# A change to a kernel

A Trainium2 kernel in raw Bass. Each change is traced through the code before it is run; then its result is given, and at the end why.

## The inputs

From the reference program:

~~~python
kernel_name = 'mk_lm_tower_d2_tok_ids256_r4_e459e1'
~~~

The reference program's inputs, by name, type and shape:

~~~text
x: int32 [8, 1024]
L0_tok_emb_table: float32 [256, 64]
L0_tok_W1: float32 [64, 128]
L0_tok_b1: float32 [64]
L0_tok_W2: float32 [64, 64]
L0_tok_b2: float32 [64]
L0_tok_gamma: float32 [64]
L0_tok_beta: float32 [64]
L0_attn_wq: float32 [512, 65]
L0_attn_wv: float32 [512, 65]
L0_attn_wk: float32 [8, 64]
L0_attn_fanout_w: float32 [64, 65]
L0_attn_a2a: int32 [255]
L0_ffn_W_gat: float32 [64, 16]
L0_ffn_att_src: float32 [4, 4]
L0_ffn_att_dst: float32 [4, 4]
L0_ffn_b_gat: float32 [16]
L0_ffn_ln_gamma: float32 [16]
L0_ffn_ln_beta: float32 [16]
L0_ffn_W1: float32 [4, 64, 128]
L0_ffn_b1: float32 [4, 128]
L0_ffn_W2: float32 [4, 128, 64]
L0_ffn_b2: float32 [4, 64]
L0_ffn_edge_index: int32 [2, 262144]
L1_attn_Wq: float32 [64, 64]
L1_attn_Wk: float32 [64, 64]
L1_attn_Wv: float32 [64, 64]
L1_ffn_router_w: float32 [8, 64]
L1_ffn_w1: float32 [8, 64, 64]
L1_ffn_b1: float32 [8, 64]
L1_ffn_w2: float32 [8, 64, 64]
L1_ffn_b2: float32 [8, 64]
~~~

## The kernel

This version passes the check below. Parts that the changes do not touch are left out, as marked.

~~~python
import concourse.bass as bass
from concourse import mybir
from concourse.alu_op_type import AluOpType as ALU
from contextlib import ExitStack
F32 = mybir.dt.float32
BF16 = mybir.dt.bfloat16
I32 = mybir.dt.int32
U8 = mybir.dt.uint8
F16 = mybir.dt.float16
ACT = mybir.ActivationFunctionType
AX = mybir.AxisListType
P = 128
BATCH, SEQ, D = 8, 1024, 64
NODES = BATCH * SEQ
TILES = NODES // P
EDGES = 262144
COLS = EDGES // P
KEY_BASE = 0x30000000
GH, GE = 4, 4
GF = GH * GE
ROW = GF + GH
OUT = ROW + GH
# ... lines 23 to 25 left out
class Stage(ExitStack):
# ... lines 27 to 32 left out
    def sb(self, name, shape, dt=F32):
        return self.enter_context(self.nc.sbuf_tensor(self.tag + name, shape, dt))
    def ps(self, name, shape, dt=F32):
        return self.enter_context(self.nc.psum_tensor(self.tag + name, shape, dt))
    def sem(self, name):
        s = self.enter_context(self.nc.semaphore(self.tag + name))
        self.used.append(s)
        return s
# ... lines 41 to 49 left out
class Done:
    def __init__(self, sem, base=0):
        self.sem, self.base, self.n = sem, base, 0
    def add(self, instruction, by=1):
        instruction.then_inc(self.sem, by)
        self.n += by
        return self.base + self.n
    def wait(self, engine):
        engine.wait_ge(self.sem, self.base + self.n)
# ... lines 59 to 84 left out
def load_all(engine, pairs, sem):
    for tile, array in pairs:
        engine.dma_start(tile, array).then_inc(sem, 16)
def on_every_partition(array, n):
    return array.rearrange("(o n) -> o n", o=1).to_broadcast([P, n])
class Norm:
    def __init__(self, nc, ctx, name, T, n):
# ... lines 92 to 94 left out
        self.std = ctx.sb(name + "_std", [P, T])
        self.inv = ctx.sb(name + "_inv", [P, T])
        self.var_ready = ctx.sem(name + "_var_ready")
# ... lines 98 to 118 stand in the diff
        self.nc.scalar.activation(self.std[:, :], self.var[:, :], ACT.Sqrt).then_inc(self.std_ready, 1)
def token_tables(nc, c, w, tab_h, tab_x, tab_xt):
    with Stage(nc, c) as ctx:
        sb = ctx.sb
        sem = ctx.sem
        emb_t, w1_t, b1 = sb("emb_t", [D, VOCAB]), sb("w1_t", [D, D]), sb("b1", [D, 1])
        w2_t, gamma, beta = sb("w2_t", [D + 1, D]), sb("gamma", [P, D]), sb("beta", [P, D])
        hid = sb("hid", [D + 1, VOCAB])
        centred, square = sb("centred", [P, 2, D]), sb("square", [P, 2, D])
        hid_ps = ctx.ps("hid_ps", [D, VOCAB])
        out_ps = ctx.ps("out_ps", [P, 2, D])
        xt_ps = ctx.ps("xt_ps", [D, VOCAB])
        loaded, hid_done, act_done, out_done, x_done, xt_done, step = map(
            sem, ("loaded", "hid_done", "act_done", "out_done", "x_done", "xt_done", "step"))
        n1, n2 = Norm(nc, ctx, "n1", 2, D), Norm(nc, ctx, "n2", 2, D)
        with nc.Block() as block:
# ... lines 135 to 140 left out
            def _(pe):
                pe.wait_ge(loaded, 16 * 6)
                nc.tensor.matmul(hid_ps[:, :], w1_t[:, :], emb_t[:, :], start=True, stop=True).then_inc(hid_done, 1)
# ... lines 144 to 178 left out
class WordTiles:
    HALF, BLOCKS, PAIRS = 64, VOCAB // 64, HEADS0 // 2
# ... lines 181 to 183 left out
        sb = s.sb
# ... lines 185 to 195 left out
    def sum_gaps(self, pe, first, last):
        nc, HALF = self.nc, self.HALF
        for n in range(first, last):
            row, u = divmod(n, HALF)
# ... lines 200 to 211 left out
    def make_gaps(self, act, first, last):
        for n in range(first, last):
            row, u = divmod(n, self.HALF)
# ... lines 215 to 218 left out
            self.nc.scalar.activation(self.gap[:, n % self.AHEAD], self.query[:, row // 4], ACT.Relu,
                                      bias=self.negkey[:, n:n + 1]).then_inc(self.gap_ready, 1)
def word_projections(nc, c, w, tab_xt, t):
    HALF, BLOCKS, PAIRS = t.HALF, t.BLOCKS, t.PAIRS
    with Stage(nc, c) as ctx:
        sb, ps, sem = ctx.sb, ctx.ps, ctx.sem
# ... lines 225 to 297 left out
def word_values(nc, c, w, tab_h, tab_x, t, words, chosen, chosen_table, plain_table):
    HALF, BLOCKS, PAIRS = t.HALF, t.BLOCKS, t.PAIRS
    with Stage(nc, c) as ctx:
        sb, ps, sem = ctx.sb, ctx.ps, ctx.sem
# ... lines 302 to 304 left out
        inv = sb("inv", [P, 2, HEADS0, BATCH])
# ... lines 306 to 417 left out
SPLITS, GROUPS, SLOTS = 3, 3, 6
# ... lines 419 to 427 left out
        sb = ctx.sb
# ... lines 429 to 537 left out
        hot_ready, picked, kept_ready, told, read = (
            ctx.sem(s) for s in ("hot_ready", "picked", "kept_ready", "told", "read"))
# ... lines 540 to 609 left out
def sort_edges(nc, c, edge_index, codes, sorted_keys, wt):
# ... lines 611 to 613 left out
    with Stage(nc, c) as ctx:
        sb = ctx.sb
# ... lines 616 to 628 left out
        with nc.Block() as block:
# ... lines 630 to 729 left out
            def _(act):
                for k in range(LAST - PHASES):
                    for i, tile in enumerate((rows[0], cols[0])):
                        wt.make_gaps(act, shares[2 * k + i], shares[2 * k + i + 1])
                        for n, q in enumerate(range(4)):
                            act.wait_ge(turned, 8 * k + 4 * i + n + 1)
                            nc.scalar.copy(tile[:, q * 4 * P:(q + 1) * 4 * P].rearrange("p (i n) -> p i n", i=4),
                                           turn_ps[q][:, :, :]).then_inc(evacuated, 1)
                wt.make_gaps(act, shares[-2], shares[-1])
# ... lines 739 to 745 stand in the diff
        previous, zero_fill = sb("previous", [P, 1]), sb("zero_fill", [P, COLS])
        node_i = sb("node_i", [P, TILES, P], I32)
        mine_i, mine = sb("mine_i", [P, TILES], I32), sb("mine", [P, TILES])
# ... lines 749 to 755 left out
        valid, total, after = sb("valid", [P, 1]), sb("total", [P, 1]), sb("after", [P, TILES])
# ... lines 757 to 759 left out
        names, filled, step, dst_ready, part_ready, shifted, kept, below_ready, matched, blocks_ready, start_ready, next_in = (
            ctx.sem(s) for s in ("names", "filled", "step", "dst_ready", "part_ready", "shifted", "kept", "below_ready", "matched",
                                 "blocks_ready", "start_ready", "next_in"))
        got_in = ctx.pool_sem("got_in")
        with nc.Block() as block:
            @block.gpsimd
            def _(pool):
                nc.gpsimd.iota(node_i[:, :, :], [[1, TILES], [TILES, P]], base=0, channel_multiplier=0)
                nc.gpsimd.iota(mine_i[:, :], [[1, TILES]], base=0, channel_multiplier=TILES).then_inc(names, 1)
                nc.gpsimd.memset(zero_fill[:, :], 0.0).then_inc(filled, 1)
                pool.wait_ge(blocks_ready, 1)
                pool.wait_ge(kept, 16)
                for t in range(TILES):
                    nc.gpsimd.indirect_dma_start(got[:, t], None, sorted_dst,
                                                 bass.IndirectOffsetOnAxis(ap=block_i[:, t:t + 1], axis=0)).then_inc(got_in, 16)
            @block.sync
            def _(sp):
                sp.wait_ge(dst_ready, 1)
                sp.dma_start(sorted_dst.rearrange("(p b) n -> p (b n)", p=P), dst[:, :]).then_inc(kept, 16)
                with nc.allow_non_contiguous_dma(reason="one column"):
                    sp.dma_start(previous[1:P, :], dst[0:P - 1, COLS - 1:COLS]).then_inc(shifted, 16)
                sp.wait_ge(part_ready, 1)
                sp.dma_start(earlier[1:P, :, :], part[0:P - 1, :, :]).then_inc(shifted, 16)
                sp.wait_ge(filled, 1)
                for q in range(GH):
                    sp.dma_start(start_rows.rearrange("(p c) o -> p (c o)", p=P)[:, q * COLS:(q + 1) * COLS],
                                 zero_fill[:, :]).then_inc(filled, 16)
# ... lines 787 to 793 stand in the diff
                pe.wait_ge(below_ready, 1)
                for t in range(TILES):
                    for k in range(2):
# ... lines 797 to 801 left out
            def _(dve):
# ... lines 803 to 838 left out
                for j in range(TILES // 16):
                    tiles = slice(16 * j, 16 * j + 16)
# ... lines 841 to 875 left out
        sb = ctx.sb
# ... lines 877 to 919 left out
def look_up(nc, c, words, chosen, chosen_table, plain_table, node_t):
    HALF = SEQ // 2
    with Stage(nc, c) as ctx:
        sb = ctx.sb
# ... lines 924 to 974 left out
    T4 = 4
# ... lines 976 to 1009 left out
EXPERTS = 8
T4 = 4
def norm_project(nc, c, h, x_t, weight, proj, add_back=False):
    with Stage(nc, c) as ctx:
        sb = ctx.sb
        n = 0 if proj is None else proj.shape[2]
        centred, square = sb("centred", [P, TILES, D]), sb("square", [P, TILES, D])
# ... lines 1017 to 1023 left out
        norm = Norm(nc, ctx, "norm", TILES, D)
# ... lines 1025 to 1089 left out
def experts(nc, c, x_t, gates, h, w1, b1, w2, b2):
    E = gates.shape[2]
    width = E * D // 4
    with Stage(nc, c) as ctx:
        sb = ctx.sb
        w1_sb, b1_sb = sb("w1_sb", [P, 4, P]), sb("b1_sb", [P, 4])
        w2_sb, b2_sb = sb("w2_sb", [P, 4, width]), sb("b2_sb", [P, E, D])
        hid = sb("hid", [P, 2, 4, T4, P])
        y, mix = sb("y", [P, 4, E, D]), sb("mix", [P, 4, D])
        hid_ps = [ctx.ps(f"hid_ps{j}", [P, T4, P]) for j in range(4)]
        y_ps = [ctx.ps(f"y_ps{j}", [P, E, D]) for j in range(2)]
        loaded, hid_done, hid_read, y_done, y_read, go, scaled, summed, stored, padded = (
            ctx.sem(s) for s in
            ("loaded", "hid_done", "hid_read", "y_done", "y_read", "go", "scaled", "summed", "stored", "padded"))
        N = 2 * T4
        LOOPS = TILES // T4 // 2
        with nc.Block() as block:
# ... lines 1107 to 1111 left out
            def _(pe):
                def up(number, first, e):
                    pe.wait_ge(hid_read, number * 4 + (e + 1))
                    pe.sem_inc(go, 1)
                    nc.tensor.matmul(hid_ps[e][:, :, :], w1_sb[:, e], x_t[:, bass.ds(first, T4)], start=True,
                                     stop=True).then_inc(hid_done, 1)
# ... lines 1118 to 1148 left out
            def _(dve):
                def add_bias(i, k):
                    dve.wait_ge(y_done, i * N + (k + 1))
                    dve.wait_ge(summed, i * N + (k + 1))
                    nc.vector.tensor_tensor(y[:, k % 4], y_ps[k % 2][:, :, :], b2_sb[:, :, :], ALU.add).then_inc(y_read, 1)
                def add_up(i, k):
                    dve.wait_ge(scaled, i * N + (k + 1))
                    dve.wait_ge(stored, i * N + (k + 1))
                    nc.vector.tensor_reduce(mix[:, k % 4], y[:, k % 4].rearrange("p e d -> p d e"), AX.X, ALU.add).then_inc(summed, 1)
                nc.vector.memset(w1_sb[D:P, :, :], 0.0).then_inc(padded, 1)
                nc.vector.memset(x_t[D:P, :, :], 0.0).then_inc(padded, 1)
                dve.sem_inc(summed, 4)
# ... lines 1161 to 1168 left out
            def _(pool):
                def scale(i, k):
                    pool.wait_ge(y_read, i * N + (k + 3))
                    nc.gpsimd.tensor_tensor(y[:, k % 4], y[:, k % 4], gates[:, bass.ds(i * N + k, 1)].squeeze(1).unsqueeze(2).to_broadcast([P, E, D]),
                                            ALU.mult).then_inc(scaled, 1)
                def store(i, k):
                    tile = bass.ds(i * N + k, 1)
                    pool.wait_ge(summed, i * N + (k + 5))
                    nc.gpsimd.tensor_tensor(h[:, tile].squeeze(1), h[:, tile].squeeze(1), mix[:, k % 4], ALU.add).then_inc(stored, 1)
                pool.sem_inc(stored, 4)
                with pool.Fori(0, LOOPS) as i:
                    for k in range(N + 2):
                        if k < N:
# ... lines 1182 to 1188 stand in the diff
        done.add(nc.vector.memset(rank[:, :, e:e + 1], 0.0))
        if e:
            done.add(nc.vector.tensor_tensor(rank[:, :, 0:e], score[:, :, 0:e], mine.to_broadcast([P, TILES, e]), ALU.is_ge))
# ... lines 1192 to 1197 stand in the diff
    done.add(nc.vector.tensor_scalar(rank[:, :, :], gates[:, :, :], 2.0, None, ALU.is_lt))
    done.add(nc.vector.tensor_reduce(top[:, :], score[:, :, :], AX.X, ALU.max))
# ... lines 1200 to 1205 stand in the diff
    done.add(nc.vector.tensor_reduce(top[:, :], gates[:, :, :], AX.X, ALU.add))
    done.wait(dve)
    done.add(nc.vector.reciprocal(top[:, :], top[:, :]))
    done.wait(dve)
    done.add(nc.vector.tensor_tensor(gates[:, :, :], gates[:, :, :], top[:, :].unsqueeze(2).to_broadcast([P, TILES, E]), ALU.mult))
    done.wait(dve)
def send_nodes(nc, c, w, proj, own_score, start_i, start_rows):
    with Stage(nc, c) as ctx:
        sb = ctx.sb
# ... lines 1215 to 1218 left out
        with nc.Block() as block:
# ... lines 1220 to 1223 left out
            def _(dve):
# ... lines 1225 to 1229 left out
                nc.vector.tensor_reduce(own[:, :, :], tmp[:, 0].rearrange("p t (h e) -> p t h e", h=GH), AX.X, ALU.add).then_inc(ready, 1)
                nc.vector.tensor_reduce(heads[:, :, :], tmp[:, 1].rearrange("p t (h e) -> p t h e", h=GH), AX.X, ALU.add).then_inc(ready, 1)
# ... lines 1232 to 1242 left out
def spread_heads(nc, c, start_rows, not_first, has_none, dst_term):
    with Stage(nc, c) as ctx:
        sb = ctx.sb
# ... lines 1246 to 1250 left out
        back_ps = ctx.ps("back_ps", [P, GH])
        loaded, step, pair_ready, turned, carried, back = (
# ... lines 1253 to 1287 left out
def kind_table(nc, c, w, chosen_table, plain_table, table):
    N = KINDS_HI
    with Stage(nc, c) as ctx:
        sb = ctx.sb
        gat_w = sb("gat_w", [D, GF])
        feats, square, x = sb("feats", [P, N, D]), sb("square", [P, N, D]), sb("x", [P, N, D])
        x_t, rest = sb("x_t", [D, N * P]), sb("rest", [P, N, GF])
# ... lines 1295 to 1298 left out
        norm = Norm(nc, ctx, "norm", N, D)
# ... lines 1300 to 1344 left out
        sb = ctx.sb
# ... lines 1346 to 1381 left out
EB = 128
# ... lines 1383 to 1385 left out
def aggregate(nc, c, w, code_row, masks, table, not_first, minus_low, dst_term, slot_rows, last_rows):
    with Stage(nc, c) as ctx:
        sb = ctx.sb
# ... lines 1389 to 1395 left out
        score = sb("score", [P, GH, EB])
        peak = sb("peak", [P, 2, GH, EB + 1])
        ex, weight = sb("ex", [P, 2, GH, EB]), sb("weight", [P, 2, GH, EB])
# ... lines 1399 to 1403 left out
        loaded, hot_ready, looked_up, slots_taken, taken, multiplied, step, ask, told, rows_ready, setup = (
            ctx.sem(s) for s in
            ("loaded", "hot_ready", "looked_up", "slots_taken", "taken", "multiplied", "step", "ask", "told", "rows_ready", "setup"))
        with nc.Block() as block:
# ... lines 1408 to 1452 left out
            def _(dve):
# ... lines 1454 to 1477 left out
                def edge_step(b, n, done):
# ... lines 1479 to 1512 left out
                    else:
# ... lines 1514 to 1520 left out
                        if n == 7:
                            assert done.n == STEPS_B, done.n
                            done.wait(dve)
                            dve.sem_inc(rows_ready, 1)
# ... lines 1525 to 1528 left out
                for g in range(COL_GROUPS + PER_BLOCK):
# ... lines 1530 to 1532 left out
                    if n == 0:
                        done = Done(step, b * STEPS_B)
                    if b >= 0:
                        edge_step(b, n, done)
# ... lines 1537 to 1558 stand in the diff
        peak = sb("peak", [P, TILES, GH])
# ... lines 1560 to 1566 stand in the diff
            sem, ("loaded", "step", "part_ready", "turned", "lines_ready", "ask", "told", "turned_back", "back_ready"))
        hot_ready, hot_turned, hot_free, hot_t_ready, found, found_read, go = map(
            sem, ("hot_ready", "hot_turned", "hot_free", "hot_t_ready", "found", "found_read", "go"))
        mine_in = ctx.pool_sem("mine_in")
        norm = Norm(nc, ctx, "norm", TILES, GF)
# ... lines 1572 to 1577 stand in the diff
            def _(pool):
# ... lines 1579 to 1584 stand in the diff
                for k in range(3):
                    last = nc.tensor.transpose(part_ps[:, k], part[:, k], c.ident[:, :])
                last.then_inc(turned, 1)
                pe.wait_ge(lines_ready, 1)
                nc.tensor.transpose(back_ps[:, 0], open_max[:, 1:P + 1], c.ident[0:ROW, 0:ROW])
                nc.tensor.transpose(back_ps[:, 1], open_sum[:, :], c.ident[0:ROW, 0:ROW]).then_inc(turned_back, 1)
                pe.wait_ge(back_ready, 1)
                pe.sem_inc(hot_free, 2)
                with pe.Fori(0, TILES // N8 // 2) as i:
                    for half in range(2):
                        pe.wait_ge(hot_ready, 2 * i + (half + 1))
                        for k in range(N8):
                            last = nc.tensor.transpose(hot_ps[half][:, k], one_hot[:, half, k], c.ident_b[:, :])
                        last.then_inc(hot_turned, 1)
                        pe.wait_ge(hot_t_ready, 2 * i + (half + 1))
                        pe.sem_inc(hot_free, 1)
                        pe.wait_ge(found_read, 2 * i + (half + 1))
                        pe.sem_inc(go, 1)
                        for k in range(N8):
# ... lines 1604 to 1609 stand in the diff
                nc.scalar.activation(fac[:, :, :], fac[:, :, :], ACT.Exp).then_inc(told, 1)
                act.sem_inc(found_read, 2)
# ... lines 1612 to 1636 stand in the diff
                done.wait(dve)
                done.add(v.tensor_tensor_scan(open_max[:, 1:P + 1], low[:, :], line[:, 0], -LOW, ALU.add, ALU.max))
                done.wait(dve)
                done.add(v.tensor_tensor(fac[:, 0], open_max[:, 0:P], open_max[:, 1:P + 1], ALU.subtract))
                done.add(v.tensor_tensor(fac[:, 1], line[:, 0], open_max[:, 1:P + 1], ALU.subtract))
                done.wait(dve)
                v.tensor_scalar(fac[:, 0], fac[:, 0], 0.0, None, ALU.min).then_inc(ask, 1)
                dve.wait_ge(told, 1)
                done.add(v.tensor_tensor(fac[:, 0], fac[:, 0], line[:, 2], ALU.mult))
                done.add(v.tensor_tensor(fac[:, 1], fac[:, 1], line[:, 1], ALU.mult))
# ... lines 1647 to 1653 stand in the diff
                for out in (first_part, last_part):
                    done.add(v.tensor_scalar_add(out[:, :], out[:, :], ROUND))
                done.wait(dve)
# ... lines 1657 to 1665 left out
                done.add(v.tensor_scalar(empty[:, :], carry[:, :], float(P), -LOW, ALU.is_ge, ALU.mult))
                with dve.Fori(0, TILES // N8 // 2) as i:
                    for half in range(2):
                        dve.wait_ge(hot_free, 2 * i + (half + 1))
                        v.tensor_tensor(one_hot[:, half], carry[:, bass.ds(i * (2 * N8) + half * N8, N8)].unsqueeze(2).to_broadcast([P, N8, P]),
                                        c.iota_b[:, :].unsqueeze(1).to_broadcast([P, N8, P]), ALU.is_equal).then_inc(hot_ready, 1)
# ... lines 1672 to 1728 stand in the diff
        sb = ctx.sb
        rank, top, sx = sb("rank", [P, TILES, E]), sb("top", [P, TILES]), sb("sx", [P, 2, TILES, E])
        step, ask, told = (ctx.sem(s) for s in ("step", "ask", "told"))
        with nc.Block() as block:
            @block.vector
            def _(dve):
                top_two(nc, dve, Done(step), logits, gates, rank, top, sx[:, 0], sx[:, 1], ask, told, 1)
            @block.scalar
            def _(act):
                act.wait_ge(ask, 1)
                nc.scalar.activation(sx[:, 1], sx[:, 0], ACT.Exp).then_inc(told, 1)
def project_columns(nc, c, w, x_t, q, k, v):
    KT = SEQ // P
    WIDE = SEQ // TILES
    with Stage(nc, c) as ctx:
# ... lines 1744 to 1746 left out
        with nc.Block() as block:
# ... lines 1748 to 1751 left out
            def _(act):
                with act.Fori(0, BATCH // 2) as i:
                    for half in range(2):
                        act.wait_ge(in_read, i * 10 + (half * 5 + 1))
                        nc.scalar.copy(x[:, half].rearrange("d (p t) -> d t p", t=TILES),
                                       x_t[:, :, bass.ds(i * (2 * WIDE) + half * WIDE, WIDE)]).then_inc(x_ready, 1)
# ... lines 1758 to 1786 left out
def column_attention(nc, c, q, k, v, out_t):
    KT = SEQ // P
    MASK = -1e10
    with Stage(nc, c) as ctx:
        sb = ctx.sb
        sem = ctx.sem
# ... lines 1793 to 1804 left out
        with nc.Block() as block:
# ... lines 1806 to 1818 left out
            def _(act):
                def exponentials(s, m):
                    act.wait_ge(peak_ready, s * KT + (m + 1))
                    nc.scalar.activation(e[:, m, 0:width(m)], s_ps[m % 3][:, 0:width(m)], ACT.Exp, scale=D ** -0.5,
                                         bias=peak[:, m:m + 1], accum_out=total[:, m:m + 1]).then_inc(exp_done, 1)
# ... lines 1824 to 1835 left out
            def _(pe):
                pe.sem_inc(o_read, 1)
                pe.sem_inc(exp_done, 2)
                def scores(s, m):
                    pe.wait_ge(key_ready, s * KT + (m + 1))
                    before = {0: 2, 1: 2}.get(m, 3)
# ... lines 1842 to 1848 left out
                def mix(s, m):
# ... lines 1850 to 1904 left out
        def sb(name, shape, dt=F32):
            return whole.enter_context(nc.sbuf_tensor(name, shape, dt))
# ... lines 1907 to 1912 left out
def move(nc, c, target, source):
    with Stage(nc, c) as ctx, nc.Block() as block:
        moved = ctx.sem("moved")
        @block.sync
        def _(sp):
            sp.dma_start(target, source).then_inc(moved, 16)
            sp.wait_ge(moved, 16)
def build_tower(nc, w, out):
# ... lines 1921 to 1927 stand in the diff
        c = Constants(nc, whole)
        h = whole.enter_context(nc.sbuf_tensor("h", [P, TILES, D], F32))
        make_constants(nc, c)
        with Stage(nc, c) as s:
            gates = s.sb("gates", [P, TILES, GE])
            start_i, end_i = s.sb("start_i", [P, TILES], I32), s.sb("end_i", [P, TILES], I32)
            no_edges = s.sb("no_edges", [P, TILES])
            has_none, last_rows = s.sb("has_none", [P, 1]), s.sb("last_rows", [P, OUT])
            not_first, minus_low = s.sb("not_first", [P, COLS], BF16), s.sb("minus_low", [P, COLS], BF16)
            masks = s.sb("masks", [P, SLOTS, COLS], U8)
            table = s.sb("table", [P, SPLITS, GROUPS, SLOTS, GF], BF16)
            proj, own_score = s.sb("proj", [P, TILES, GF]), s.sb("own_score", [P, TILES, GH])
            with Stage(nc, c) as t:
# ... lines 1941 to 1945 left out
                with Stage(nc, c) as u:
                    wt = WordTiles(nc, u)
                    word_projections(nc, c, w, tab_xt, wt)
                    with Stage(nc, c) as v:
                        sorted_keys = v.sb("sorted_keys", [P, COLS])
                        with Stage(nc, c) as z:
                            codes = z.sb("codes", [P, COLS])
# ... lines 1953 to 1959 stand in the diff
                with Stage(nc, c) as u:
                    node_t = u.sb("node_t", [D, NODES])
                    look_up(nc, c, words, chosen, chosen_table, plain_table, node_t)
                    to_nodes(nc, c, node_t[:, :], h, False)
# ... lines 1964 to 1979 stand in the diff
            norm_project(nc, c, h, x_t, None, None)
            with Stage(nc, c) as t:
                q, k = t.sb("q", [D, NODES]), t.sb("k", [D, NODES])
                v = t.sb("v", [P, BATCH, SEQ // P, D])
                project_columns(nc, c, w, x_t, q, k, v)
                column_attention(nc, c, q, k, v, out_t)
            to_nodes(nc, c, out_t[:, :], h, True)
        with Stage(nc, c) as s:
            x_t, gates = s.sb("x_t", [P, TILES, P]), s.sb("gates", [P, TILES, EXPERTS])
# ... lines 1989 to 2047 left out
~~~

## The check

Each version is built for the chip and then run in the instruction-level simulator with its race detector on. The run must end, and the outputs must be finite and agree with the reference within bounds. A version can fail by a data race, a semaphore race, a deadlock, NaN or inf, wrong values, a read of memory that it has not written, or a refusal by the build. The simulator fills memory that was never written with NaN and refuses most reads of bytes that still belong to an earlier tile. The race detector takes semaphore waits and drains, with what follows from them, as order. Queue order serves between TensorE's matmuls and transposes, except in the row-tile case below; on another engine it does not order a compute instruction's write after an earlier compute instruction's read, whatever the distance. It also counts as data races, when nothing orders them, two engines on one PSUM bank and 32-partition quadrant, reads included; two matmuls from different row tiles of one tiling mode into one bank and quadrant; and two Pool instructions in which different Q7 cores both read or both write the same 16 partitions, the cores being counted from each operand's start partition. A wait on an engine's compute instruction covers its earlier compute instructions. Most reads of SBUF or PSUM bytes last written under another tensor's name are refused, padding included.

## Change 1, to the kernel above

~~~diff
--- before.py
+++ after.py
@@ -98,21 +98,28 @@
         self.std_ready = ctx.sem(name + "_std_ready")
     def wide(self, stat):
         return stat[:, :].unsqueeze(2).to_broadcast([P, self.T, self.n])
-    def centre(self, dve, done, x, centred, square):
+    def centre(self, dve, done, x, centred, square, between=lambda: None):
         v = self.nc.vector
         done.add(v.tensor_reduce(self.mean[:, :], x, AX.X, ALU.add))
+        between()
         done.wait(dve)
         done.add(v.tensor_scalar_mul(self.mean[:, :], self.mean[:, :], 1.0 / self.n))
+        between()
         done.wait(dve)
         done.add(v.tensor_tensor(centred, x, self.wide(self.mean), ALU.subtract))
+        between()
         done.wait(dve)
         done.add(v.tensor_tensor(square, centred, centred, ALU.mult))
+        between()
         done.wait(dve)
         done.add(v.tensor_reduce(self.var[:, :], square, AX.X, ALU.add))
+        between()
         done.wait(dve)
         v.tensor_scalar(self.var[:, :], self.var[:, :], 1.0 / self.n, EPS, ALU.mult, ALU.add).then_inc(self.var_ready, 1)
+        between()
         dve.wait_ge(self.std_ready, 1)
         done.add(v.reciprocal(self.inv[:, :], self.std[:, :]))
+        between()
         done.wait(dve)
     def root(self, act):
         act.wait_ge(self.var_ready, 1)
@@ -739,7 +746,7 @@
                 wt.read_row(act, wt.UNITS // wt.HALF - 1)
 BLOCK = 64
 BLOCKS = COLS // BLOCK
-def find_segments(nc, c, sorted_keys, sorted_dst, start_rows, not_first, minus_low, has_none, start_i, end_i, empty):
+def find_segments(nc, c, sorted_keys, sorted_dst, start_rows, x_rows, not_first, minus_low, has_none, start_i, end_i, empty):
     with Stage(nc, c) as ctx:
         sb = ctx.sb
         dst_i, dst = sb("dst_i", [P, COLS], I32), sb("dst", [P, COLS])
@@ -787,7 +794,9 @@
                 sp.wait_ge(start_ready, 1)
                 with nc.allow_non_contiguous_dma(reason="one column"):
                     sp.dma_start(after[0:P - 1, TILES - 1:TILES], start[1:P, 0:1]).then_inc(next_in, 16)
-                sp.wait_ge(filled, 1 + 16 * GH)
+                for q in range(4):
+                    sp.dma_start(x_rows[D:P].rearrange("d t n -> d (t n)")[:, q * COLS:(q + 1) * COLS], zero_fill[0:D, :]).then_inc(filled, 16)
+                sp.wait_ge(filled, 1 + 16 * (GH + 4))
                 sp.wait_ge(kept, 16)
             @block.tensor
             def _(pe):
@@ -1182,7 +1191,7 @@
                             scale(i, k)
                         if k >= 2:
                             store(i, k - 2)
-def top_two(nc, dve, done, score, gates, rank, top, exp_in, exp_out, act_ask, act_told, asked):
+def top_two(nc, dve, done, score, gates, rank, top, exp_in, exp_out, act_ask, act_told, asked, between=lambda: None):
     E = score.shape[2]
     for e in range(E):
         mine = score[:, :, e:e + 1]
@@ -1192,6 +1201,7 @@
         if e < E - 1:
             done.add(nc.vector.tensor_tensor(rank[:, :, e + 1:E], score[:, :, e + 1:E],
                                              mine.to_broadcast([P, TILES, E - 1 - e]), ALU.is_gt))
+        between()
         done.wait(dve)
         done.add(nc.vector.tensor_reduce(gates[:, :, e:e + 1], rank[:, :, :], AX.X, ALU.add))
         done.wait(dve)
@@ -1200,6 +1210,7 @@
     done.wait(dve)
     nc.vector.tensor_tensor(exp_in[:, :, :], score[:, :, :], top[:, :].unsqueeze(2).to_broadcast([P, TILES, E]),
                             ALU.subtract).then_inc(act_ask, 1)
+    between()
     dve.wait_ge(act_told, asked)
     done.add(nc.vector.tensor_tensor(gates[:, :, :], exp_out[:, :, :], rank[:, :, :], ALU.mult))
     done.wait(dve)
@@ -1537,22 +1548,35 @@
                     if g < COL_GROUPS:
                         take(g)
                 v.tensor_copy(last_rows[:, :], rows[:, 1, EB - 1])
-def finish_graph(nc, c, w, end_i, start_i, no_edges, proj, own_score, slot_rows, last_rows, has_none, gates):
+def finish_graph(nc, c, w, end_i, start_i, no_edges, proj, own_score, slot_rows, last_rows, has_none, gates, x_rows, h):
     with Stage(nc, c) as ctx:
         sb = ctx.sb
         sem = ctx.sem
         N8 = 8
+        FIRST, FOR_POOL = 16, 24
+        ACT_AFTER = (6, 8, 10)
+        x_t, y = sb("x_t", [P, TILES, P]), sb("y", [P, TILES, GE, D])
+        w1_sb, b1_sb = sb("w1_sb", [P, GE, P]), sb("b1_sb", [P, GE])
+        w2_sb, b2_sb = sb("w2_sb", [P, GE, D]), sb("b2_sb", [P, GE, D])
+        hid = sb("hid", [P, 2, GE, T4, P])
+        mix = sb("mix", [P, 2, T4, D])
+        hid_ps = [ctx.ps(f"hid_ps{j}", [P, T4, P]) for j in range(4)]
+        y_ps = [ctx.ps(f"y_ps{j}", [P, 2 * GE, D]) for j in range(4)]
+        x_in, experts_in, padded, hid_done, hid_read, y_done, y_read, gates_ready, mixing, pool_mixing, first_done = (
+            sem(n) for n in ("x_in", "experts_in", "padded", "hid_done", "hid_read", "y_done", "y_read", "gates_ready", "mixing",
+                             "pool_mixing", "first_done"))
         part = sb("part", [P, 3, ROW])
         line = sb("line", [ROW, 3, P])
         open_max, open_sum = sb("open_max", [ROW, P + 1]), sb("open_sum", [ROW, P])
         low = sb("low", [ROW, P])
         fac = sb("fac", [ROW, 2, P])
         back = sb("back", [P, 2, ROW])
-        one_hot, one_hot_t = sb("one_hot", [P, 2, N8, P], BF16), sb("one_hot_t", [P, 2, N8, P])
-        hot_ps = [ctx.ps(f"hot_ps{j}", [P, N8, P], BF16) for j in range(2)]
-        found_ps = [ctx.ps(f"found_ps{j}", [P, N8, 2 * ROW]) for j in range(2)]
-        part_ps = ctx.ps("part_ps", [ROW, 3, P])
-        back_ps = ctx.ps("back_ps", [P, 2, ROW])
+        one_hot_t = hid[:, 0].rearrange("p e k n -> p (e k) n").rearrange("p (a k) n -> p a k n", a=2)
+        one_hot = hid[:, 1].bitcast(BF16).rearrange("p e k n -> p (e k n)")[:, 0:2 * N8 * P].rearrange("p (a k n) -> p a k n", a=2, k=N8)
+        hot_ps = [hid_ps[j][:, :, :].bitcast(BF16).rearrange("p a (b n) -> p (a b) n", b=2) for j in range(2)]
+        found_ps = [hid_ps[2 + j][:, :, :].rearrange("p a n -> p (a n)")[:, 0:N8 * 2 * ROW].rearrange("p (k f) -> p k f", k=N8) for j in range(2)]
+        part_ps = y_ps[0][:, :, :].rearrange("p a d -> p (a d)")[0:ROW, 0:3 * P].rearrange("p (k n) -> p k n", k=3)
+        back_ps = y_ps[1][:, :, :].rearrange("p a d -> p (a d)")[:, 0:2 * ROW].rearrange("p (k n) -> p k n", k=2)
         first_part, last_part = sb("first_part", [P, TILES]), sb("last_part", [P, TILES])
         carry, empty = sb("carry", [P, TILES], BF16), sb("empty", [P, TILES])
         mine, before = sb("mine", [P, TILES, OUT]), sb("before", [P, TILES, 2 * ROW])
@@ -1560,7 +1584,9 @@
         ex, factor = sb("ex", [P, 3, TILES, GH]), sb("factor", [P, 3, TILES, GH])
         some, lowest = sb("some", [P, TILES]), sb("lowest", [P, TILES])
         inv = sb("inv", [P, TILES, GH])
-        agg, centred, square = sb("agg", [P, TILES, GF]), sb("centred", [P, TILES, GF]), sb("square", [P, TILES, GF])
+        LATE = 48
+        agg, centred, square = (y[:, LATE + 4 * j:LATE + 4 * j + 4].rearrange("p t e d -> p (t e d)").rearrange("p (t f) -> p t f", t=TILES)
+                                for j in range(3))
         gain = sb("gain", [P, 3, GF])
         score, rank, top, sx = sb("score", [P, TILES, GE]), sb("rank", [P, TILES, GE]), sb("top", [P, TILES]), sb("sx", [P, 2, TILES, GE])
         loaded, step, part_ready, turned, lines_ready, ask, told, turned_back, back_ready = map(
@@ -1572,6 +1598,9 @@
         with nc.Block() as block:
             @block.sync
             def _(sp):
+                sp.dma_start(x_t[:, :, :], x_rows).then_inc(x_in, 16)
+                load_all(sp, [(w1_sb[0:D, :, :], w["ffn_w1"]), (b1_sb[:, :], w["ffn_b1"]), (w2_sb[:, :, :], w["ffn_w2"]),
+                              (b2_sb[:, :, :], w["ffn_b2"].rearrange("(o e) d -> o e d", o=1).to_broadcast([P, GE, D]))], experts_in)
                 load_all(sp, [(gain[:, 0], on_every_partition(w["gat_b"], GF)), (gain[:, 1], on_every_partition(w["ln_gamma"], GF)),
                               (gain[:, 2], on_every_partition(w["ln_beta"], GF))], loaded)
             @block.gpsimd
@@ -1579,6 +1608,19 @@
                 for t in range(TILES):
                     nc.gpsimd.indirect_dma_start(mine[:, t], None, slot_rows,
                                                  bass.IndirectOffsetOnAxis(ap=end_i[:, t:t + 1], axis=0)).then_inc(mine_in, 16)
+                pool.wait_ge(gates_ready, 1)
+                pool.wait_ge(y_read, FOR_POOL)
+                for n in range(FOR_POOL // T4):
+                    tiles = slice(n * T4, (n + 1) * T4)
+                    pool_done = Done(pool_mixing, 5 * n)
+                    if n:
+                        pool_done.wait(pool)
+                    pool_done.add(nc.gpsimd.tensor_tensor(y[:, tiles], y[:, tiles], gates[:, tiles].unsqueeze(3).to_broadcast([P, T4, GE, D]),
+                                                          ALU.mult))
+                    pool_done.wait(pool)
+                    for e in range(GE):
+                        pool_done.add(nc.gpsimd.tensor_tensor(h[:, tiles], h[:, tiles], y[:, tiles, e], ALU.add))
+                        pool_done.wait(pool)
             @block.tensor
             def _(pe):
                 pe.wait_ge(part_ready, 1)
@@ -1604,6 +1646,30 @@
                             last = nc.tensor.matmul(found_ps[half][:, k], one_hot_t[:, half, k],
                                                     back[:, :, :].rearrange("p a f -> p (a f)"), start=True, stop=True)
                         last.then_inc(found, 1)
+                def up(group, e):
+                    if group:
+                        pe.wait_ge(hid_read, GE * (group - 1) + e + 1)
+                    nc.tensor.matmul(hid_ps[e][:, :, :], w1_sb[:, e], x_t[:, group * T4:(group + 1) * T4], start=True, stop=True).then_inc(hid_done, 1)
+                def down(group, k):
+                    t = group * T4 + k
+                    if k == 0:
+                        pe.wait_ge(hid_read, GE * (group + 1))
+                    if t >= 4:
+                        pe.wait_ge(y_read, t - 3)
+                    for e in range(GE):
+                        last = nc.tensor.matmul(y_ps[k][:, e], hid[:, group % 2, e, k], w2_sb[:, e], start=True, stop=True)
+                    last.then_inc(y_done, 1)
+                pe.wait_ge(padded, 1)
+                pe.wait_ge(x_in, 16)
+                pe.wait_ge(experts_in, 16 * 4)
+                pe.wait_ge(found_read, TILES // N8 + 2)
+                for e in range(GE):
+                    up(0, e)
+                for group in range(TILES // T4):
+                    for k in range(T4):
+                        if group + 1 < TILES // T4:
+                            up(group + 1, k)
+                        down(group, k)
             @block.scalar
             def _(act):
                 act.wait_ge(ask, 1)
@@ -1612,25 +1678,47 @@
                 with act.Fori(0, TILES // N8 // 2) as i:
                     for half in range(2):
                         act.wait_ge(hot_turned, 2 * i + (half + 1))
-                        nc.scalar.copy(one_hot_t[:, half], hot_ps[half][:, :, :]).then_inc(hot_t_ready, 1)
+                        nc.scalar.copy(one_hot_t[:, half], hot_ps[half]).then_inc(hot_t_ready, 1)
                         act.wait_ge(found, 2 * i + (half + 1))
-                        nc.scalar.copy(before[:, bass.ds(i * (2 * N8) + half * N8, N8)], found_ps[half][:, :, :]).then_inc(found_read, 1)
-                act.wait_ge(ask, 2)
-                nc.scalar.activation(factor[:, :, :, :], ex[:, :, :, :], ACT.Exp).then_inc(told, 1)
-                norm.root(act)
-                act.wait_ge(ask, 3)
-                nc.scalar.activation(sx[:, 1], sx[:, 0], ACT.Exp).then_inc(told, 1)
+                        nc.scalar.copy(before[:, bass.ds(i * (2 * N8) + half * N8, N8)], found_ps[half]).then_inc(found_read, 1)
+                act.wait_ge(experts_in, 16 * 4)
+                for group in range(TILES // T4):
+                    for e in range(GE):
+                        act.wait_ge(hid_done, GE * group + e + 1)
+                        if group >= 2:
+                            act.wait_ge(y_done, T4 * (group - 1))
+                        nc.scalar.activation(hid[:, group % 2, e], hid_ps[e][:, :, :], ACT.Gelu, bias=b1_sb[:, e:e + 1]).then_inc(hid_read, 1)
+                    if group == ACT_AFTER[0]:
+                        act.wait_ge(ask, 2)
+                        nc.scalar.activation(factor[:, :, :, :], ex[:, :, :, :], ACT.Exp).then_inc(told, 1)
+                    elif group == ACT_AFTER[1]:
+                        norm.root(act)
+                    elif group == ACT_AFTER[2]:
+                        act.wait_ge(ask, 3)
+                        nc.scalar.activation(sx[:, 1], sx[:, 0], ACT.Exp).then_inc(told, 1)
             @block.vector
             def _(dve):
                 v = nc.vector
                 done = Done(step)
+                seen, calls = [0], [0]
+                def add_bias():
+                    t = seen[0]
+                    if t < TILES:
+                        seen[0] += 1
+                        dve.wait_ge(y_done, t + 1)
+                        v.tensor_tensor(y[:, t], y_ps[t % T4][:, 0:GE], b2_sb[:, :, :], ALU.add).then_inc(y_read, 1)
+                def between():
+                    calls[0] += 1
+                    if calls[0] % 2 == 0:
+                        add_bias()
                 done.add(v.tensor_copy(part[:, 0, 0:GF].rearrange("p (h e) -> p h e", h=GH),
                                        last_rows[:, ROW:OUT].unsqueeze(2).to_broadcast([P, GH, GE])))
                 v.tensor_copy(part[:, 0, GF:ROW], last_rows[:, ROW:OUT])
                 v.tensor_copy(part[:, 1], last_rows[:, 0:ROW])
                 v.tensor_copy(part[:, 2], has_none[:, :].to_broadcast([P, ROW])).then_inc(part_ready, 1)
+                v.memset(w1_sb[D:P, :, :], 0.0).then_inc(padded, 1)
                 dve.wait_ge(turned, 1)
-                done.add(v.tensor_copy(line[:, :, :], part_ps[:, :, :]))
+                done.add(v.tensor_copy(line[:, :, :], part_ps))
                 done.add(v.memset(open_max[:, 0:1], -LOW))
                 done.wait(dve)
                 done.add(v.tensor_scalar(low[:, :], line[:, 2], -1.0, LOW, ALU.add, ALU.mult))
@@ -1647,7 +1735,7 @@
                 done.wait(dve)
                 v.tensor_tensor_scan(open_sum[:, :], fac[:, 0], fac[:, 1], 0.0, ALU.mult, ALU.add).then_inc(lines_ready, 1)
                 dve.wait_ge(turned_back, 1)
-                v.tensor_copy(back[:, :, :], back_ps[:, :, :]).then_inc(back_ready, 1)
+                v.tensor_copy(back[:, :, :], back_ps).then_inc(back_ready, 1)
                 for out, slots in ((first_part, start_i), (last_part, end_i)):
                     done.add(v.tensor_scalar(out[:, :], slots[:, :], 1.0 / COLS, 0.5 / COLS - 0.5, ALU.mult, ALU.add))
                 done.wait(dve)
@@ -1672,57 +1760,95 @@
                 done.add(v.tensor_scalar(some[:, :], no_edges[:, :], -1.0, 1.0, ALU.mult, ALU.add))
                 done.add(v.tensor_scalar(lowest[:, :], no_edges[:, :], -LOW, None, ALU.mult))
                 done.wait(dve)
+                dve.wait_ge(experts_in, 16 * 4)
+                dve.wait_ge(found_read, TILES // N8 + 2)
+                for _ in range(FIRST):
+                    add_bias()
                 dve.wait_ge(mine_in, 16 * TILES)
                 done.add(v.tensor_tensor(mine[:, :, :], mine[:, :, :], some[:, :].unsqueeze(2).to_broadcast([P, TILES, OUT]), ALU.mult))
+                between()
                 done.wait(dve)
                 done.add(v.tensor_tensor(mine[:, :, ROW:OUT], mine[:, :, ROW:OUT], lowest[:, :].unsqueeze(2).to_broadcast([P, TILES, GH]), ALU.add))
                 dve.wait_ge(found_read, TILES // N8 + 2)
                 done.add(v.tensor_tensor(before[:, :, GF:ROW], before[:, :, GF:ROW], empty[:, :].unsqueeze(2).to_broadcast([P, TILES, ROW - GF]), ALU.add))
+                between()
                 done.wait(dve)
                 done.add(v.tensor_tensor(peak[:, :, :], mine[:, :, ROW:OUT], before[:, :, GF:ROW], ALU.max))
+                between()
                 done.wait(dve)
                 done.add(v.tensor_tensor(peak[:, :, :], peak[:, :, :], own_score[:, :, :], ALU.max))
+                between()
                 done.wait(dve)
                 done.add(v.tensor_tensor(ex[:, 0], mine[:, :, ROW:OUT], peak[:, :, :], ALU.subtract))
                 done.add(v.tensor_tensor(ex[:, 2], own_score[:, :, :], peak[:, :, :], ALU.subtract))
                 v.tensor_tensor(ex[:, 1], before[:, :, GF:ROW], peak[:, :, :], ALU.subtract).then_inc(ask, 1)
+                assert (seen[0] - 1) // T4 < ACT_AFTER[0], seen[0]
+                between()
                 dve.wait_ge(told, 2)
                 def by_head(x):
                     return x.rearrange("p t (h e) -> p t h e", h=GH)
                 def wide(x):
                     return x.unsqueeze(3).to_broadcast([P, TILES, GH, GE])
-                done.add(v.tensor_tensor(by_head(agg[:, :, :]), by_head(mine[:, :, 0:GF]), wide(factor[:, 0]), ALU.mult))
-                done.add(v.tensor_tensor(by_head(centred[:, :, :]), by_head(before[:, :, ROW:ROW + GF]), wide(factor[:, 1]), ALU.mult))
+                done.add(v.tensor_tensor(by_head(agg), by_head(mine[:, :, 0:GF]), wide(factor[:, 0]), ALU.mult))
+                done.add(v.tensor_tensor(by_head(centred), by_head(before[:, :, ROW:ROW + GF]), wide(factor[:, 1]), ALU.mult))
                 done.add(v.tensor_tensor(inv[:, :, :], mine[:, :, GF:ROW], factor[:, 0], ALU.mult))
                 done.add(v.tensor_tensor(peak[:, :, :], before[:, :, ROW + GF:2 * ROW], factor[:, 1], ALU.mult))
-                done.wait(dve)
-                done.add(v.tensor_tensor(agg[:, :, :], agg[:, :, :], centred[:, :, :], ALU.add))
-                done.add(v.tensor_tensor(by_head(square[:, :, :]), by_head(proj[:, :, :]), wide(factor[:, 2]), ALU.mult))
+                between()
+                done.wait(dve)
+                done.add(v.tensor_tensor(agg, agg, centred, ALU.add))
+                done.add(v.tensor_tensor(by_head(square), by_head(proj[:, :, :]), wide(factor[:, 2]), ALU.mult))
                 done.add(v.tensor_tensor(peak[:, :, :], peak[:, :, :], factor[:, 2], ALU.add))
-                done.wait(dve)
-                done.add(v.tensor_tensor(agg[:, :, :], agg[:, :, :], square[:, :, :], ALU.add))
+                between()
+                done.wait(dve)
+                done.add(v.tensor_tensor(agg, agg, square, ALU.add))
                 done.add(v.scalar_tensor_tensor(inv[:, :, :], inv[:, :, :], 1e-16, peak[:, :, :], ALU.add, ALU.add))
+                between()
                 done.wait(dve)
                 done.add(v.reciprocal(inv[:, :, :], inv[:, :, :]))
-                done.wait(dve)
-                done.add(v.tensor_tensor(by_head(agg[:, :, :]), by_head(agg[:, :, :]), wide(inv[:, :, :]), ALU.mult))
+                between()
+                done.wait(dve)
+                done.add(v.tensor_tensor(by_head(agg), by_head(agg), wide(inv[:, :, :]), ALU.mult))
                 dve.wait_ge(loaded, 48)
+                between()
                 done.wait(dve)
                 def row(k):
                     return gain[:, k].unsqueeze(1).to_broadcast([P, TILES, GF])
-                done.add(v.tensor_tensor(agg[:, :, :], agg[:, :, :], row(0), ALU.add))
-                done.wait(dve)
-                norm.centre(dve, done, agg[:, :, :], centred[:, :, :], square[:, :, :])
-                done.add(v.tensor_tensor(centred[:, :, :], centred[:, :, :], norm.wide(norm.inv), ALU.mult))
+                done.add(v.tensor_tensor(agg, agg, row(0), ALU.add))
+                between()
+                done.wait(dve)
+                assert (seen[0] + 4 - 1) // T4 < ACT_AFTER[1], seen[0]
+                norm.centre(dve, done, agg, centred, square, between)
+                done.add(v.tensor_tensor(centred, centred, norm.wide(norm.inv), ALU.mult))
+                between()
                 done.wait(dve)
                 for k, op in ((1, ALU.mult), (2, ALU.add)):
-                    done.add(v.tensor_tensor(centred[:, :, :], centred[:, :, :], row(k), op))
-                    done.wait(dve)
-                done.add(v.tensor_reduce(score[:, :, :], centred[:, :, :].rearrange("p t (h e) -> p t e h", h=GH), AX.X, ALU.add))
+                    done.add(v.tensor_tensor(centred, centred, row(k), op))
+                    between()
+                done.wait(dve)
+                done.add(v.tensor_reduce(score[:, :, :], centred.rearrange("p t (h e) -> p t e h", h=GH), AX.X, ALU.add))
+                between()
                 done.wait(dve)
                 done.add(v.tensor_scalar_mul(score[:, :, :], score[:, :, :], 1.0 / GH))
-                done.wait(dve)
-                top_two(nc, dve, done, score, gates, rank, top, sx[:, 0], sx[:, 1], ask, told, 3)
+                between()
+                done.wait(dve)
+                assert (seen[0] + 4 - 1) // T4 < ACT_AFTER[2], seen[0]
+                top_two(nc, dve, done, score, gates, rank, top, sx[:, 0], sx[:, 1], ask, told, 3, between)
+                assert seen[0] <= LATE, seen[0]
+                dve.sem_inc(gates_ready, 1)
+                mixed = Done(mixing)
+                dve.wait_ge(y_read, TILES // 2)
+                for n in range((TILES - FOR_POOL) // T4):
+                    first = FOR_POOL + n * T4
+                    tiles = slice(first, first + T4)
+                    while seen[0] < min(first + 2 * T4, TILES):
+                        add_bias()
+                    dve.wait_ge(y_read, first + T4)
+                    mixed.add(v.tensor_tensor(y[:, tiles], y[:, tiles], gates[:, tiles].unsqueeze(3).to_broadcast([P, T4, GE, D]), ALU.mult))
+                    mixed.wait(dve)
+                    mixed.add(v.tensor_reduce(mix[:, n % 2], y[:, tiles].rearrange("p t e d -> p t d e"), AX.X, ALU.add))
+                    mixed.wait(dve)
+                    mixed.add(v.tensor_tensor(h[:, tiles], h[:, tiles], mix[:, n % 2], ALU.add))
+                mixed.wait(dve)
 def route(nc, c, logits, gates):
     E = logits.shape[2]
     with Stage(nc, c) as ctx:
@@ -1921,7 +2047,7 @@
     def dram(name, shape, dt=F32):
         return nc.dram_tensor(name, shape, dt).ap()
     sorted_dst, start_rows = dram("sorted_dst", (EDGES // BLOCK, BLOCK)), dram("start_rows", (EDGES, GH))
-    x_rows = dram("x_rows", (D, TILES, P))
+    x_rows = dram("x_rows", (P, TILES, P))
     slot_rows = dram("slot_rows", (EDGES, OUT))
     lo_row, hi_row, code_row = dram("lo_row", (EDGES,), F16), dram("hi_row", (EDGES,), U8), dram("code_row", (EDGES,), F16)
     with ExitStack() as whole:
@@ -1953,7 +2079,7 @@
                             name_edges(nc, c, w, codes, lo_row, hi_row, wt)
                             sort_edges(nc, c, w["edges"], codes, sorted_keys, wt)
                         lay_codes(nc, c, sorted_keys, code_row, masks)
-                        find_segments(nc, c, sorted_keys, sorted_dst, start_rows, not_first, minus_low, has_none, start_i, end_i, no_edges)
+                        find_segments(nc, c, sorted_keys, sorted_dst, start_rows, x_rows, not_first, minus_low, has_none, start_i, end_i, no_edges)
                     word_values(nc, c, w, tab_h, tab_x, wt, words, chosen, chosen_table, plain_table)
                 clear_semaphores(nc, c)
                 kind_table(nc, c, w, chosen_table, plain_table, table)
@@ -1964,16 +2090,13 @@
             with Stage(nc, c) as t:
                 x_t = t.sb("x_t", [D, TILES, P])
                 norm_project(nc, c, h, x_t, w["gat_w"], proj)
-                move(nc, c, x_rows, x_t[:, :, :])
+                move(nc, c, x_rows[0:D], x_t[:, :, :])
             send_nodes(nc, c, w, proj, own_score, start_i, start_rows)
             with Stage(nc, c) as u:
                 dst_term = u.sb("dst_term", [P, GH, COLS])
                 spread_heads(nc, c, start_rows, not_first, has_none, dst_term)
                 aggregate(nc, c, w, code_row, masks, table, not_first, minus_low, dst_term, slot_rows, last_rows)
-            finish_graph(nc, c, w, end_i, start_i, no_edges, proj, own_score, slot_rows, last_rows, has_none, gates)
-            x_t = s.sb("x_t", [P, TILES, P])
-            move(nc, c, x_t[0:D, :, :], x_rows)
-            experts(nc, c, x_t, gates, h, w["ffn_w1"], w["ffn_b1"], w["ffn_w2"], w["ffn_b2"])
+            finish_graph(nc, c, w, end_i, start_i, no_edges, proj, own_score, slot_rows, last_rows, has_none, gates, x_rows, h)
         clear_semaphores(nc, c)
         with Stage(nc, c) as s:
             x_t, out_t = s.sb("x_t", [D, TILES, P]), s.sb("out_t", [D, NODES])
~~~

### Trace

1. Hunks in order.
- `Norm.centre` gains `between`, called seven times.
- `find_segments` gains `x_rows` and four zero DMAs into `x_rows[D:P]`; the `filled` target becomes 1 + 16*8 = 129.
- `top_two` gains `between`: once per `e`, and once after `exp_in`.
- `finish_graph` allocates `x_t`, `y`, expert weights, `hid`, `mix`, eight PSUM tensors and eleven semaphores. The old PSUM tensors and one-hots become views.
- Sync loads the expert inputs. Pool mixes tiles 0..23. PE gains `up`/`down`, ACT gains Gelu with three interleaved jobs, and DVE gains `add_bias`, `between` and the mixing of tiles 24..63.
- `build_tower` widens `x_rows` and drops the `experts` call.

2. Space. `hid_ps` is 4 x 2048 B and `y_ps` is 4 x (8*64*4 = 2048 B), so all eight banks are used. New SBUF is `x_t` 32 KiB, `y` 64, `hid` 16, and `w1_sb`, `w2_sb`, `b2_sb`, `mix` 6: 118 KiB. The older tiles of the stage come to about 35 KiB. The printed outer tiles (`h`, `masks`, `not_first` and others) are about 44.5 KiB. That is near 198 of 208 KiB; the contents of `Constants` are left out, so the exact total cannot be formed, but no printed line exceeds the limit.

3. Are the aliased views in bounds? `found_ps` takes 8*40 = 320 of 512 words. `hot_ps` is [P,4,256] BF16 seen as [P,8,128]. `part_ps` takes 384 words. `one_hot` takes 2048 of 4096 BF16 elements. All fit, and the tensor name is kept.

4. Does `up(0, e)` overwrite `hot_ps` or `found_ps` while ACT reads them? PE has `pe.wait_ge(found_read, TILES // N8 + 2)`, that is 10: two from `act.sem_inc(found_read, 2)` and eight copies. Every ACT copy has then finished. `y_ps[0]` and `y_ps[1]` were read by DVE before `lines_ready` and `back_ready`, both of which PE waits for. Closed.

5. Padding. Rows D..127 of `x_t` come from `x_rows[D:P]`, filled by four slices of 2048 (4*2048 = 64*128) and awaited at 129. `v.memset(w1_sb[D:P...` covers the weight rows before `padded`. No unwritten byte feeds the matmul.

6. Pipeline, first trips. PE runs `up(0,0..3)`, then per group and k it runs `up(group+1,k)` and `down(group,k)`. `down` on tile t >= 4 waits `y_read >= t - 3`, because tile t reuses the bank of tile t-4. DVE runs `FIRST = 16` calls of `add_bias`, each waiting `y_done >= t+1`. Tile 15 lies in group 3. Its `down` waits `y_read >= 12`, reachable, and Gelu groups 0..3 need nothing held back. The count reaches `y_read` = 16.

7. DVE from there to `ask`. `between` adds a bias only on even calls. Call 1 follows `mine * some`; call 2 (`before + empty`) adds tile 16; call 3 is the first `peak`; call 4 (second `peak`) adds tile 17. `ex` then raises `ask` to 2. The assert has seen = 18: 17 // 4 = 4 < 6, so it passes. Call 5 is odd and adds nothing. Next is `dve.wait_ge(told, 2)`, with `y_read` at 18 and no further bias possible until ACT answers.

8. Can ACT answer? The second `told` comes only inside `if group == ACT_AFTER[0]`, that is group 6, after all four Gelu of that group. Gelu (6,3) waits `hid_done >= 4*6 + 3 + 1 = 28`, which is `up(6,3)`. The loop on PE for group 5 is:
- k=0: `up(6,0)`, `down(5,0)`, t=20, needs `y_read >= 17`: holds.
- k=1: `up(6,1)`, `down(5,1)`, t=21, needs 18: holds.
- k=2: `up(6,2)`, `down(5,2)`, t=22, needs 19: only 18 were given.
- k=3: `up(6,3)` stands behind that wait.

9. Is there any other incrementer of `y_read`, or of `told`? `y_read` is a new name and its only `then_inc` is in `add_bias` on DVE. `told` is raised by ACT's earlier Exp, by `factor`, and by the later `sx` Exp. PE waits for DVE, DVE for ACT, ACT for PE. The cycle holds on every schedule: each engine's waits stand in its instruction stream, and the Trainium skill lets PE pull only weight loads ahead, with matmuls kept in program order.

10. Could the ACT waits of earlier groups hide an escape? Group 6's `y_done >= 20` is met by tiles 0..19, and `up(6,e)` needs `hid_read >= 20 + e + 1`, which group 5's Gelu supplies. ACT therefore does stop exactly at (6,3), short of `ask`.

11. Remaining places. `dve.wait_ge(y_read, TILES // 2)` asks for 32. Up to it `between` is called 11 times before `centre`, 7 in it, 5 after it and 5 in `top_two`: 28 calls, 14 biases, 30 in all. DVE would wait on its own later instructions, a second hang.

12. The gain loop moves `done.wait(dve)` out of the loop. The k=2 in-place add on `centred` then follows the k=1 multiply, with call 20's `add_bias` between them. That bias waits `y_done >= 26`, which only implies `y_read` 22, earlier than the multiply. The k=2 read after the k=1 write is unordered, a data race. DVE reaches this loop only after `told` 2.

13. Pool mixing uses `gates_ready`, and `y_read >= 24`, with `Done` bases 5n; tiles 0..23 are disjoint from those of DVE. It closes.

14. Weighing. The three-engine cycle at `told` 2 is met before both the racing loop and the wait for 32, and it is independent of timing. The forecast is that the run stops in `finish_graph`, with PE at tile 22, ACT at Gelu (6,3) and DVE at `told` 2. The main uncertainty is a build refusal on space.

Verdict before the run: it deadlocks (chance of passing: 3 in 100).

### Result

The version deadlocked.

~~~text
DeadlockException: Deadlock detected!
simulate(): machine quiescent with 52 timeline(s) still parked — deadlock:
  core 0 I-17197: parked on SemWait { wait: SyncWait { sync_type: semaphore, id: 100, ant_name: Some("s27_gates_ready"), wait_mode: sem_ge_imm, wait_value: Some(1), wait_reg: None }, receive_overhead_ns: 8 }
  core 0 I-17496: parked on SemWait { wait: SyncWait { sync_type: semaphore, id: 255, ant_name: Some("s27_y_read"), wait_mode: sem_ge_imm, wait_value: Some(19), wait_reg: None }, receive_overhead_ns: 29 }
  core 0 I-17906: parked on SemWait { wait: SyncWait { sync_type: semaphore, id: 252, ant_name: Some("s27_hid_done"), wait_mode: sem_ge_imm, wait_value: Some(28), wait_reg: None }, receive_overhead_ns: 4 }
[cut]
~~~

## Trying a fix

Steps 7 and 8 hold: `y_read` 19 is PE at tile 22, `hid_done` 28 is ACT before `ask`. The message is cut before DVE. `FIRST = 22` supplies all three ACT stops and step 11's wait; step 12's race needs `done.wait(dve)` back inside the gain loop.

~~~diff
--- before.py
+++ after.py
@@ -1554,5 +1554,5 @@
         sem = ctx.sem
         N8 = 8
-        FIRST, FOR_POOL = 16, 24
+        FIRST, FOR_POOL = 22, 24
         ACT_AFTER = (6, 8, 10)
         x_t, y = sb("x_t", [P, TILES, P]), sb("y", [P, TILES, GE, D])
@@ -1825,5 +1825,5 @@
                     done.add(v.tensor_tensor(centred, centred, row(k), op))
                     between()
-                done.wait(dve)
+                    done.wait(dve)
                 done.add(v.tensor_reduce(score[:, :, :], centred.rearrange("p t (h e) -> p t e h", h=GH), AX.X, ALU.add))
                 between()
~~~

ACT's jobs after groups 6, 8 and 10 need `y_read` 19, 27 and 35. DVE now has 24, 30 and 36 at those waits, and 36 covers `TILES // 2`. The asserts give 5 < 6, 7 < 8 and 9 < 10, and 36 stays under `LATE`. Space is unchanged. The gain loop is ordered again. A race or a wrong value that the deadlock hid, perhaps on left-out lines, is the remaining risk. Chance of passing: 85 in 100.

The patched version passed the check.

The run confirms that the program now ends and passes the check; the patched version was not run on a chip. The patch cures the hang. It gives up a little interleaving: six more biases stand before the first `between`. The asserts still bound only the upper side, so `FIRST = 20` would hang at `told` 3 unflagged; lower bounds there would mend that. The moved `done.wait(dve)` was not tested alone.

## Why change 1 failed

The rule comes from the code: a job placed after Gelu group g must not need more `y_read` than DVE has given when it stops for that job. The asserts bound only the other side. Before the change no such count existed: `finish_graph` ran ACT's three jobs without the expert pipeline, and `experts` ran afterwards in its own stage.

The jobs after groups 8 and 10 would also have hung with `FIRST = 16` (not run): DVE has given 24 before `std_ready`, where 27 are needed, and 30 before `told` 3, where 35 are needed.

A chip would hang too: the Trainium skill on hangs lists unsatisfiable semaphore waits as a cause.

The trace in hindsight. The forecast was right. Step 8 decided it, on step 7's count of 18. Step 11's count of 30 against a wait for 32 holds, but the step passed over the cycles at `std_ready` and at `told` 3, which would come before that wait (not run). The patched version keeps the wait for 32 and meets it with 36. Step 12's race was not run alone; the patched version puts `done.wait(dve)` back inside the loop. Step 2 rested partly on left-out constants; the version was built and reached the simulator, which settles the space doubt.

To carry over. When one engine's side job is placed inside a pipelined loop, count how far the pipeline can get with the credits the requesting engine has issued at its wait, and check that the job's position is within that reach as well as late enough.
